# A change to a kernel

A Trainium2 kernel in raw Bass. Each change is traced through the code before it is run; then its result is given, and at the end why.

## The inputs

From the reference program:

~~~python
kernel_name = 'mk_xattn_ffn_d4_seqx_r8_e91ff7'
~~~

The reference program's inputs, by name, type and shape:

~~~text
x: float32 [128, 64, 128]
ctx_1024: float32 [128, 64, 128]
mask_Bx1xSxS2_if1: int32 [128, 1, 64, 64]
mask_Bx1x1xS2_bk0: bool [128, 1, 1, 64]
mask_Bx1xSxS2_ik1: int32 [128, 1, 64, 64]
mask_BxSxS2_ik1: int32 [128, 64, 64]
L0_xattn_W_q: float32 [128, 128]
L0_xattn_b_q: float32 [128]
L0_xattn_W_k: float32 [128, 128]
L0_xattn_b_k: float32 [128]
L0_xattn_W_v: float32 [128, 128]
L0_xattn_b_v: float32 [128]
L0_xattn_W_o: float32 [128, 128]
L0_xattn_b_o: float32 [128]
L0_ffn_gate_w: float32 [128, 8]
L0_ffn_gate_b: float32 [8]
L0_ffn_expert_w: float32 [8, 128, 128]
L0_ffn_expert_b: float32 [8, 128]
L1_xattn_Wq: float32 [128, 128]
L1_xattn_Wk: float32 [128, 128]
L1_xattn_Wv: float32 [128, 128]
L1_xattn_Wo: float32 [128, 128]
L1_xattn_rel_bias: float32 [16, 32]
L1_ffn_gate_w: float32 [2, 128]
L1_ffn_w1: float32 [2, 128, 512]
L1_ffn_b1: float32 [2, 512]
L1_ffn_w2: float32 [2, 512, 128]
L1_ffn_b2: float32 [2, 128]
L1_ffn_sw1: float32 [128, 512]
L1_ffn_sb1: float32 [512]
L1_ffn_sw2: float32 [512, 128]
L1_ffn_sb2: float32 [128]
L2_xattn_Wq: float32 [128, 128]
L2_xattn_bq: float32 [128]
L2_xattn_Wk: float32 [128, 128]
L2_xattn_bk: float32 [128]
L2_xattn_Wv: float32 [128, 128]
L2_xattn_bv: float32 [128]
L2_xattn_Wo: float32 [128, 128]
L2_xattn_bo: float32 [128]
L2_ffn_router_w: float32 [7, 128]
L2_ffn_routing_bias: float32 [7]
L2_ffn_sw1: float32 [352, 128]
L2_ffn_sw2: float32 [128, 352]
L2_ffn_sw3: float32 [352, 128]
L2_ffn_ew1: float32 [7, 352, 128]
L2_ffn_ew2: float32 [7, 128, 352]
L2_ffn_ew3: float32 [7, 352, 128]
L3_xattn_gamma: float32 [128]
L3_xattn_beta: float32 [128]
L3_ffn_Wq: float32 [4, 128, 128]
L3_ffn_bq: float32 [4, 128]
L3_ffn_Wk: float32 [4, 128, 128]
L3_ffn_bk: float32 [4, 128]
L3_ffn_Wv: float32 [4, 128, 128]
L3_ffn_bv: float32 [4, 128]
L3_ffn_Wg1: float32 [128, 128]
L3_ffn_bg1: float32 [128]
L3_ffn_Wg2: float32 [128, 4]
L3_ffn_bg2: float32 [4]
L3_ffn_Wo: float32 [128, 128]
L3_ffn_bo: float32 [128]
~~~

## The kernel

This version passes the check below. Parts that the changes do not touch are left out, as marked.

~~~python
from contextlib import ExitStack
import itertools
import math
import numpy as np
import concourse.bass as bass
from concourse import mybir
ALU = mybir.AluOpType
ACT = mybir.ActivationFunctionType
AX = mybir.AxisListType
F32 = mybir.dt.float32
F32R = mybir.dt.float32r
BF16 = mybir.dt.bfloat16
I32 = mybir.dt.int32
U8 = mybir.dt.uint8
P = 128
S = 64
B2 = 2
H = 16
DH = P // H
RING = 4
# ... lines 21 to 24 left out
def wait(eng, sem, n, last=None):
    if isinstance(n, int):
        if last is not None:
            n = min(n, last)
        if n <= 0:
            return
    eng.wait_ge(sem, n)
# ... lines 32 to 44 left out
def allocate(c, nc, ctx, NT):
    c.nc, c.NT = nc, NT
# ... lines 47 to 52 left out
    c.ident = c.sb("ident", [P, P])
# ... lines 54 to 56 left out
def load_x(c, x_dram, parts, sems, rel=None, first=None):
    NT = c.NT
# ... lines 59 to 61 left out
    with ExitStack() as ctx:
# ... lines 63 to 91 left out
        def _(pool):
            run = chain(pool, made)
            run(pool.memset(c.ident[:, :], 0.0))
            run(pool.affine_select(out=c.ident[:, :], in_=c.ident[:, :], compare_op=ALU.not_equal, fill=1.0,
                                   base=0, pattern=[[-1, P]], channel_multiplier=1))
            run(pool.tensor_copy(c.ident_bf[:, :], c.ident[:, :]))
# ... lines 98 to 137 left out
def spread_relative(sp, rel, spread):
    for b in range(B2):
        sp.dma_start(rel["bias"][S * b:S * b + S, :, :],
                     bass.AP(rel["scratch"].tensor, 0, [[1, S], [2 * S, H], [1, S]])).then_inc(spread, 16)
def split_relative(pool, rel, spread, made):
    bias, high, parts = rel["bias"], rel["high"], rel["parts"]
    pool.wait_ge(spread, 16 * B2)
    pool.tensor_copy(parts[0:S, :, :], bias[0:S, :, :]).then_inc(made, 1)
    pool.tensor_copy(high[S:P, :, :], bias[S:P, :, :]).then_inc(made, 1)
    pool.wait_ge(made, 2)
    pool.tensor_tensor(parts[S:P, :, :], bias[S:P, :, :], high[S:P, :, :], ALU.subtract).then_inc(made, 1)
    pool.wait_ge(made, 3)
class Scales:
# ... lines 151 to 186 left out
    def scalar(self, act):
        c = self.c
        if self.times is not None:
            dst, src, factor = self.times
            act.activation(dst, src, ACT.Copy, scale=factor).then_inc(self.times_made, 1)
# ... lines 192 to 203 left out
        def _(dve):
            scales.vector(dve)
            dve.wait_ge(scales.made, 1)
        @block.scalar
        def _(act):
            scales.scalar(act)
def attention(c, name, sems, w, mask=None, key_mask=False, rel=None, scale=1.0, ctxT=None, q_bias=None, k_bias=None,
# ... lines 211 to 217 stand in the diff
        pb = lambda n, shape: ctx.enter_context(nc.psum_tensor(f"{name}_{n}", shape, F32))
        sem = lambda n: sems(f"{name}_{n}")
        xhat = sb("xhat", [P, RING, P])
        xT = sb("xT", [P, RING, P])
        if moe:
            Wa, Wc = sb("weights_first", [P, RING, B2, 3 * P]), sb("weights_both", [P, RING, B2, 3 * P])
            wa_made, wc_made, stored = sem("wa_made"), sem("wc_made"), sem("stored")
            w_all = w["all"][:, :, :, :].rearrange("p e j n -> p (e j n)")
        ctx_sb = None if moe else sb("ctxT", [P, RING, P])
# ... lines 227 to 229 left out
        On = sb("On", [P, RING, P])
        oT = sb("oT", [P, RING, P])
        less = sb("less_max", [P, 2, H, S])
        PT = sb("probs_T", [P, 2, 8, P])
        Vb = sb("Vblk", [P, RING, B2, 8, 2, DH + 1])
        mx = sb("mx", [P, RING, H])
        rden = sb("rden", [P, RING, H])
        if masked:
            MC = 1 if key_mask else 4
            M_raw = sb("mask_raw", [P, RING, MC, S], U8 if key_mask else I32)
            Mb = sb("mask_bias", [P, RING, MC, S], BF16)
        psS = pb("S", [P, 4, 512])
        psPT = pb("PT", [P, 512])
# ... lines 243 to 249 stand in the diff
        qk_done, qk_kept, v_done, v_kept = sem("qk_done"), sem("qk_kept"), sem("v_done"), sem("v_kept")
        wide_made, mask_made, s_done = sem("wide_made"), sem("mask_made"), sem("s_done")
        max_made, less_made = sem("max_made"), sem("less_made")
        pt0_done, pt1_done, pt0_kept, pt1_kept = sem("pt0_done"), sem("pt1_done"), sem("pt0_kept"), sem("pt1_kept")
        o_done, rden_made, on_made = sem("o_done"), sem("rden_made"), sem("on_made")
        oT_done, oT_kept, y_done = sem("oT_done"), sem("oT_kept"), sem("y_done")
        mask_filled = sem("mask_filled") if key_mask else None
        x_based, x_summed, stats_made, zeroed = sem("x_based"), sem("x_summed"), sem("stats_made"), sem("zeroed")
# ... lines 258 to 272 left out
        def at(i, r, lag):
            u = i - lag
            if not isinstance(u, int) or 0 <= u < NT:
                yield u, (r - lag) % RING
# ... lines 277 to 280 left out
        def _(sp):
            def step(i, r):
# ... lines 283 to 291 left out
                for u, s in at(i, r, 0):
                    if not moe:
                        wait(sp, v_done, u - 3)
                        sp.dma_start(ctx_sb[:, s, :], ctxT[:, bass.ds(u * P, P)]).then_inc(ctx_loaded[s], 16)
# ... lines 296 to 307 left out
            if not moe:
                run_steps(sp, NT, DEPTH, RING, step)
# ... lines 310 to 317 left out
            else:
                for u in range(0, NT, GT):
                    sp.wait_ge(x_summed, u + GT)
# ... lines 321 to 324 left out
        def _(pool):
# ... lines 326 to 332 left out
            def step(i, r):
# ... lines 334 to 337 left out
                if moe:
                    for u, s in at(i, r, 1):
                        wait(pool, xhat_made, u + 1)
                for u, s in at(i, r, 3):
                    wait(pool, qk_kept, u + 1)
# ... lines 343 to 348 left out
                if not moe:
                    for u, s in at(i, r, 0):
                        wait(pool, xT_done, u - 3)
                        scales.ready(pool, u)
                        pool.tensor_scalar(xhat[:, s, :], c.x[:, u, :], c.rstd[:, bass.ds(u, 1)],
                                           c.nmr[:, bass.ds(u, 1)], ALU.mult, ALU.add).then_inc(xhat_made, 1)
# ... lines 355 to 373 left out
            run_steps(pool, NT, DEPTH, RING, step)
# ... lines 375 to 377 left out
        def _(pe):
            def transposed(u, s, half):
                for gj in range(4):
                    h = 8 * half + 2 * gj
                    mm = pe.transpose(psPT[:, P * gj:P * gj + P],
                                      less[:, s % 2, h:h + 2, :].rearrange("p h k -> p (h k)"), c.ident[:, :])
# ... lines 384 to 415 left out
            def weighted(u, s):
                for gj in range(8):
                    for q in (0, 2, 1, 3):
                        rows = slice(32 * q, 32 * q + 32)
                        mm = pe.matmul(psO[rows, 18 * gj:18 * gj + 18], PT[:, s % 2, gj, rows],
                                       Vb[:, s, q // 2, gj].rearrange("p h d -> p (h d)"),
                                       start=gj == 0, stop=True, skip_group_check=True,
                                       tile_position=(0, 32 * q))
                return mm
            def step(i, r):
                if isinstance(i, int) and 2 <= i < 6:
# ... lines 427 to 470 stand in the diff
                    transposed(u, s, 1).then_inc(pt1_done, 1)
            def moe_step(i, r):
                if isinstance(i, int) and 2 <= i < 6:
                    for _ in range(12):
                        pe.matmul(psO[:, 0:P], c.ident_bf[:, :], c.ident_bf[:, :], start=True, stop=True)
                for u, s in at(i, r, 4):
                    wait(pe, qk_kept, u + 2, NT)
                    wait(pe, v_kept, u)
                    for b in range(B2):
                        for h in range(2):
                            mm = pe.matmul(psQKV[S * h:S * h + S, 256 + S * b:256 + S * b + S].rearrange(
# ... lines 482 to 485 left out
                    mm.then_inc(v_done, 1)
                scores(i, r)
                for u, s in at(i, r, 1):
                    wait(pe, xhat_made, u + 1)
                    wait(pe, xT_kept, u)
                    wait(pe, x_summed, u - 6)
# ... lines 492 to 498 stand in the diff
                    transposed(u, s, 0).then_inc(pt0_done, 1)
                for u, s in at(i, r, 2):
                    wait(pe, xT_kept, u + 1)
                    wait(pe, qk_kept, u)
                    wait(pe, v_kept, u - 1)
                    wait(pe, wc_made, u + 1)
                    for o in (0, P):
                        for b in range(B2):
                            mm = pe.matmul(psQKV[:, o + S * b:o + S * b + S], Wc[:, s, b, o:o + P],
                                           xT[:, s, S * b:S * b + S], start=o == 0 and b == 0, stop=True,
                                           skip_group_check=True)
                    mm.then_inc(qk_done, 1)
                for u, s in at(i, r, 6):
                    wait(pe, oT_kept, u)
                    wait(pe, v_kept, u + 1)
                    wait(pe, pt1_kept, u + 1)
                    weighted(u, s).then_inc(o_done, 1)
                for u, s in at(i, r, 7):
# ... lines 517 to 523 stand in the diff
                    transposed(u, s, 1).then_inc(pt1_done, 1)
            run_steps(pe, NT, DEPTH, RING, moe_step if moe else step)
        @block.scalar
# ... lines 527 to 532 stand in the diff
                        _, first_at = nc.values_load_multi_w_load_instructions(
                            moe["at"][0:1, 0, bass.ds(B2 * u, B2)], engines=(mybir.EngineType.Activation,),
                            min_val=0, max_val=3 * 3 * P, skip_runtime_bounds_check_because=IN_RANGE)
                for u, s in at(i, r, 4):
                    if isinstance(u, int) and u == 0:
                        act.wait_ge(zeroed, 3)
                    wait(act, v_done, u + 1)
                    wait(act, o_done, u - 3)
                    for h in range(2):
                        if not moe:
# ... lines 543 to 583 stand in the diff
                    wait(act, wide_made, u - 3)
                    qd, kd = still, flat
                    if moe:
                        for b in range(B2):
                            cols = slice(S * b, S * b + S)
                            act.activation(qd[:, s, cols], psQKV[:, cols], ACT.Identity, scale=scale,
                                           bias=moe["q_bias"][:, bass.ds(B2 * u + b, 1)])
                            last = act.activation(kd[:, s, cols], psQKV[:, P + S * b:P + S * b + S], ACT.Identity,
                                                  bias=moe["k_bias"][:, bass.ds(B2 * u + b, 1)])
                        last.then_inc(qk_kept, 1)
                    elif q_bias is not None:
                        scales.ready(act, u, True)
                        act.activation(qd[:, s, :], psQKV[:, 0:P], ACT.Identity, scale=scale, bias=q_bias)
                        act.activation(kd[:, s, :], psQKV[:, P:2 * P], ACT.Identity, bias=k_bias).then_inc(qk_kept, 1)
                    else:
                        act.activation(qd[:, s, :], psQKV[:, 0:P], ACT.Copy)
                        act.activation(kd[:, s, :], psQKV[:, P:2 * P], ACT.Copy).then_inc(qk_kept, 1)
                if moe:
                    for u, s in at(i, r, 0):
                        act.activation(Wa[:, s, 1, :], w_all[:, bass.ds(first_at[1], 3 * P)], ACT.Copy,
                                       scale=moe["two"][:, 0, bass.ds(B2 * u + 1, 1)]).then_inc(wa_made, 1)
                for u, s in at(i, r, 5):
                    wait(act, pt1_done, u + 1)
                    act.activation(PT[:, s % 2, 4:8, :].rearrange("p g n -> p (g n)"), psPT[:, :], ACT.Exp
                                   ).then_inc(pt1_kept, 1)
                for u, s in at(i, r, 0) if moe else ():
                    wait(act, xT_done, u - 3)
                    act.activation(xhat[:, s, :], c.x[:, u, :], ACT.Identity, bias=c.nmr[:, bass.ds(u, 1)],
                                   scale=c.rstd[:, bass.ds(u, 1)]).then_inc(xhat_made, 1)
            run_steps(act, NT, DEPTH, RING, step)
        @block.vector
        def _(dve):
            if scales:
                scales.vector(dve)
            def step(i, r):
# ... lines 619 to 623 left out
                if moe:
                    for u, s in at(i, r, 1):
# ... lines 626 to 628 left out
                        wait(dve, xT_done, u + 1)
                        wait(dve, v_done, u - 3)
                        dve.tensor_copy(xT[:, s, :], psTY[:, 0:P]).then_inc(xT_kept, 1)
# ... lines 632 to 639 left out
                if moe:
                    for u, s in at(i, r, 1):
                        wait(dve, wa_made, u + 1)
                        for b in range(B2):
                            last = dve.scalar_tensor_tensor(
                                out=Wc[:, s, b, :], in0=w_all[:, bass.ds(second_at[b], 3 * P)],
                                scalar=moe["two"][:, 1, bass.ds(B2 * u + b, 1)], in1=Wa[:, s, b, :],
                                op0=ALU.mult, op1=ALU.add)
# ... lines 648 to 667 stand in the diff
                    for q in chunks_at.get(i, ()):
                        dve.wait_ge(c.landed[q], 16)
                        for t in range(q * CH, q * CH + CH):
                            dve.bn_stats(c.stats[:, t, :], c.x[:, t, :]).then_inc(rest_stats, 1)
                    if i == 8:
                        dve.wait_ge(rest_stats, NT - ready)
                        rest.moments(dve, 0, 0)
# ... lines 675 to 694 left out
            run_steps(dve, NT, DEPTH, RING, step)
            if not moe:
                dve.wait_ge(stats_made, NT)
def linear_attention(c, name, sems, w, mask, scale, ctxT, q_bias, k_bias, v_bias, out_bias, times):
    nc, NT = c.nc, c.NT
    DEPTH = 8
    FILL = 1e-9
    with ExitStack() as ctx:
        sb = lambda n, shape, dt=F32: ctx.enter_context(nc.sbuf_tensor(f"{name}_{n}", shape, dt))
        pb = lambda n, shape: ctx.enter_context(nc.psum_tensor(f"{name}_{n}", shape, F32))
        sem = lambda n: sems(f"{name}_{n}")
        xhat, xT = sb("xhat", [P, RING, P]), sb("xT", [P, RING, P])
        ctx_sb = sb("ctxT", [P, RING, P])
# ... lines 708 to 715 left out
        Q, K, Y = P, 2 * P, P
        ctx_loaded = [sem(f"ctx_loaded{r}") for r in range(RING)]
        mask_loaded = [sem(f"mask_loaded{r}") for r in range(RING)]
        cleared, xhat_made, xT_done, xT_kept = sem("cleared"), sem("xhat_made"), sem("xT_done"), sem("xT_kept")
        v_done, v_kept, qk_done, qk_kept = sem("v_done"), sem("v_kept"), sem("qk_done"), sem("qk_kept")
        wide_made, s_done = sem("wide_made"), sem("s_done")
        filled, w_made, pv_done, pv_kept = sem("filled"), sem("w_made"), sem("pv_done"), sem("pv_kept")
        y_done, x_based, x_summed, stats_made = sem("y_done"), sem("x_based"), sem("x_summed"), sem("stats_made")
        scales = Scales(c, name, sems, times=times)
        def at(i, r, lag):
            u = i - lag
            if not isinstance(u, int) or 0 <= u < NT:
                yield u, (r - lag) % RING
# ... lines 729 to 732 left out
        def _(sp):
            def step(i, r):
                for u, s in at(i, r, 0):
                    wait(sp, qk_done, u - 3)
                    sp.dma_start(ctx_sb[:, s, :], ctxT[:, bass.ds(u * P, P)]).then_inc(ctx_loaded[s], 16)
                    wait(sp, w_made, u - 3)
                    sp.dma_start(M_raw[:, s, :], mask[bass.ds(u * P, P), :]).then_inc(mask_loaded[s], 16)
            run_steps(sp, NT, DEPTH, RING, step)
        @block.gpsimd
        def _(pool):
            pool.memset(Vj[:, :, :], 0.0).then_inc(cleared, 1)
            def step(i, r):
                for u, s in at(i, r, 3):
                    wait(pool, qk_kept, u + 1)
# ... lines 747 to 754 left out
                for u, s in at(i, r, 1):
                    wait(pool, xhat_made, u + 1)
                    pool.tensor_tensor(c.x[:, u, :], c.x[:, u, :], out_bias, ALU.add).then_inc(x_based, 1)
            run_steps(pool, NT, DEPTH, RING, step)
        @block.tensor
        def _(pe):
            def step(i, r):
# ... lines 762 to 775 left out
                for u, s in at(i, r, 2):
                    wait(pe, qk_kept, u)
                for u, s in at(i, r, 1):
                    wait(pe, xhat_made, u + 1)
                    if u == 1:
                        wait(pe, xT_kept, u)
                    pe.transpose(psTQK[:, 0:P], xhat[:, s, :], c.ident[:, :]).then_inc(xT_done, 1)
                for u, s in at(i, r, 6):
                    wait(pe, x_summed, u)
                for u, s in at(i, r, 2):
                    wait(pe, v_kept, u)
                    wait(pe, ctx_loaded[s], turns(u, s))
                    pe.matmul(psVY[:, 0:P], ctx_sb[:, s, :], w["v"][:, 0, :], start=True, stop=True,
                              skip_group_check=True).then_inc(v_done, 1)
                for u, s in at(i, r, 6):
                    if u >= NT - 4:
                        wait(pe, v_kept, NT)
                    wait(pe, pv_kept, u + 1)
                    pe.matmul(psVY[:, Y:Y + P], X[:, s % 2, :], w["o"][:, :], start=True, stop=True,
                              skip_group_check=True).then_inc(y_done, 1)
                for u, s in at(i, r, 2):
                    wait(pe, xT_kept, u + 2, NT)
                    pe.matmul(psTQK[:, K:K + P], w["k"][:, 0, :], ctx_sb[:, s, :], start=True, stop=True,
# ... lines 799 to 801 left out
                for u, s in at(i, r, 5):
                    if u >= NT - 3:
                        wait(pe, v_kept, u + 1)
# ... lines 805 to 813 left out
            run_steps(pe, NT, DEPTH, RING, step)
        @block.scalar
        def _(act):
            scales.scalar(act)
            def step(i, r):
                for u, s in at(i, r, 1):
                    wait(act, xT_done, u + 1)
                    wait(act, qk_done, u - 3)
                    act.activation(xT[:, s, :], psTQK[:, 0:P], ACT.Copy).then_inc(xT_kept, 1)
                for u, s in at(i, r, 0):
                    wait(act, xT_done, u - 3)
                    scales.ready(act, u)
                    act.activation(xhat[:, s, :], c.x[:, u, :], ACT.Identity, bias=c.nmr[:, bass.ds(u, 1)],
                                   scale=c.rstd[:, bass.ds(u, 1)]).then_inc(xhat_made, 1)
                for u, s in at(i, r, 2):
# ... lines 829 to 832 left out
                    act.activation(flat[:, s, :], psTQK[:, Q:Q + P], ACT.Identity, scale=scale, bias=q_bias)
                    act.activation(still[:, s, :], psTQK[:, K:K + P], ACT.Identity, bias=k_bias).then_inc(qk_kept, 1)
                for u, s in at(i, r, 5):
                    wait(act, pv_done, u + 1)
                    wait(act, y_done, u - 1)
                    act.activation(X[:, s % 2, :].rearrange("p (b n) -> p b n", b=B2), psX[:, :, 0:S], ACT.Copy
                                   ).then_inc(pv_kept, 1)
            run_steps(act, NT, DEPTH, RING, step)
        @block.vector
        def _(dve):
            scales.vector(dve)
            def step(i, r):
# ... lines 845 to 852 left out
                for u, s in at(i, r, 6):
                    wait(dve, y_done, u + 1)
                    wait(dve, x_based, u + 1)
                    dve.tensor_tensor(c.x[:, u, :], psVY[:, Y:Y + P], c.x[:, u, :], ALU.add).then_inc(x_summed, 1)
                for u, s in at(i, r, 2):
                    wait(dve, v_done, u + 1)
                    wait(dve, y_done, u - 3)
# ... lines 860 to 865 left out
                    dve.tensor_tensor(diagonal, by_head(psVY[:, 0:P]), by_head(v_bias), ALU.add).then_inc(v_kept, 1)
                for u, s in at(i, r, 7):
                    wait(dve, x_summed, u + 1)
                    dve.bn_stats(c.stats[:, u, :], c.x[:, u, :]).then_inc(stats_made, 1)
            run_steps(dve, NT, DEPTH, RING, step)
            dve.wait_ge(stats_made, NT)
def prepare_relu(c, name, sems, w1, w2, ob, gate, gd):
    nc = c.nc
    with ExitStack() as ctx:
# ... lines 875 to 879 left out
        def _(act):
            act.activation(w1[1], w1[0], ACT.Copy).then_inc(hi_made, 1)
            scales.scalar(act)
            act.activation(w2[1], w2[0], ACT.Copy).then_inc(hi_made, 1)
# ... lines 884 to 899 left out
def products(pe, out, whi, wlo, xhi, xlo, first=True, last=True):
    pe.matmul(out, whi, xlo, start=first, stop=False, skip_group_check=True)
    pe.matmul(out, wlo, xhi, start=False, stop=False, skip_group_check=True)
    return pe.matmul(out, whi, xhi, start=False, stop=last, skip_group_check=True)
GT = 4
N4 = GT * P
class Front:
    def __init__(self, c, name, ctx, sems, extra=0):
        nc = c.nc
        self.c = c
        self.xhat = ctx.enter_context(nc.sbuf_tensor(name + "_xhat", [P, 2, GT, P + extra], F32))
        self.xh = ctx.enter_context(nc.sbuf_tensor(name + "_xh", [P, 2, N4], F32R))
        self.xl = ctx.enter_context(nc.sbuf_tensor(name + "_xl", [P, 2, N4], F32R))
        self.psT = ctx.enter_context(nc.psum_tensor(name + "_psT", [P, N4], F32))
        self.xhat_made, self.xT_done = sems(name + "_xhat_made"), sems(name + "_xT_done")
        self.hi_made, self.lo_made = sems(name + "_xh_made"), sems(name + "_xl_made")
    def vector_norm(self, dve, u, s):
        wait(dve, self.xT_done, u - 1)
        for k in range(GT):
            t = u * GT + k
            last = dve.tensor_scalar(self.xhat[:, s, k, :], self.c.x[:, t, :], self.c.rstd[:, bass.ds(t, 1)],
                                     self.c.nmr[:, bass.ds(t, 1)], ALU.mult, ALU.add)
        last.then_inc(self.xhat_made, 1)
    def scalar_norm(self, act, u, s):
        wait(act, self.xT_done, u - 1)
        for k in range(GT):
            t = u * GT + k
            last = act.activation(self.xhat[:, s, k, :], self.c.x[:, t, :], ACT.Identity,
                                  bias=self.c.nmr[:, bass.ds(t, 1)], scale=self.c.rstd[:, bass.ds(t, 1)])
        last.then_inc(self.xhat_made, 1)
    def tensor_transpose(self, pe, u, s):
        wait(pe, self.xhat_made, u + 1)
        wait(pe, self.lo_made, u)
        for k in range(GT):
            last = pe.transpose(self.psT[:, P * k:P * k + P], self.xhat[:, s, k, :], self.c.ident[:, :])
        last.then_inc(self.xT_done, 1)
    def scalar_hi(self, act, u, s):
        wait(act, self.xT_done, u + 1)
        act.activation(self.xh[:, s, :], self.psT[:, :], ACT.Copy).then_inc(self.hi_made, 1)
# ... lines 939 to 942 left out
    def at(i, r, lag):
        u = i - lag
        if not isinstance(u, int) or 0 <= u < NG:
            yield u, (r - lag) % 2
# ... lines 947 to 957 left out
def gate_logits(c, name, sems, gate, bias, E, r):
    nc, NT, NG = c.nc, c.NT, c.NT // GT
    with ExitStack() as ctx:
        xT = ctx.enter_context(nc.sbuf_tensor(name + "_xT", [P, 2, N4], F32))
        wide = ctx.enter_context(nc.sbuf_tensor(name + "_wide", [P, WIDE], F32))
        rowsT = ctx.enter_context(nc.sbuf_tensor(name + "_rowsT", [P, 2, P], F32))
        psT = ctx.enter_context(nc.psum_tensor(name + "_psT", [P, 2, N4], F32))
# ... lines 965 to 976 left out
        def _(pool):
            widen(pool, wide, gate, E, widened)
            pool.iota(r.xhat[:, :, P:P + 1].bitcast(I32), pattern=[[P, NT], [0, 1]], base=0,
# ... lines 980 to 988 left out
        def _(act):
            for u in range(NG):
                if u == NG // 2:
                    act.wait_ge(w_landed, 16)
                    act.activation(r.shared_hi[:, 0, :], staged[:, :], ACT.Copy).then_inc(w_hi, 1)
                for k in range(GT - 1):
                    t = u * GT + k
                    act.activation(r.xhat[:, t, 0:P], c.x[:, t, :], ACT.Identity, bias=c.nmr[:, t:t + 1],
                                   scale=c.rstd[:, t:t + 1]).then_inc(normed, 1)
        @block.tensor
        def _(pe):
            pe.wait_ge(widened, 2)
            for i in range(NG + 3):
                for u, s in group(i, 1):
                    wait(pe, kept, u - 1)
                    for k in range(GT):
# ... lines 1005 to 1008 left out
                        pe.transpose(psT[:, s, P * k:P * k + P], r.xhat[:, u * GT + k, 0:P], c.ident[:, :]
# ... lines 1010 to 1014 left out
                for u, s in group(i, 3):
                    wait(pe, r_kept, u + 1)
                    pe.transpose(psL[:, u, :], rowsT[:, s, :], c.ident[:, :]).then_inc(l_done, 1)
        @block.vector
        def _(dve):
            for i in range(NG + 3):
                for u, s in group(i, 0):
                    t = u * GT + GT - 1
                    dve.tensor_scalar(r.xhat[:, t, 0:P], c.x[:, t, :], c.rstd[:, t:t + 1], c.nmr[:, t:t + 1],
# ... lines 1024 to 1033 left out
            dve.tensor_tensor(c.logits[:, :, 0:E],
                              psL[:, :, :].rearrange("p u (k e) -> p (u k) e", e=WIDE)[:, :, 0:E],
                              bias.unsqueeze(1).broadcast_to([P, NT, E]), ALU.add).then_inc(l_kept, 1)
# ... lines 1037 to 1045 left out
def chosen_gates(c, name, sems, k, gate, bias, expert_w, expert_b, rel, E=8, THRESHOLD=0.1):
    nc, NT, NG = c.nc, c.NT, c.NT // GT
    CT = P // E
    CG, NC = CT // GT, NT // CT
    STEPS = NG + 8
    with ExitStack() as ctx:
# ... lines 1052 to 1054 left out
        xhat, xT, red = sb("xhat", [P, 2, GT, P]), sb("xT", [P, 2, N4]), sb("red", [P, 2, CT])
        psT = ctx.enter_context(nc.psum_tensor(name + "_psT", [P, 2, N4], F32))
# ... lines 1057 to 1087 left out
        def _(pool):
            widen(pool, wide, gate, E, widened)
            pool.memset(k.eb[:, :, :], 0.0).then_inc(cleared, 1)
            for u in range(NG):
# ... lines 1092 to 1094 left out
                for j in range(GT // 2, GT):
                    t = u * GT + j
                    pool.tensor_scalar(xhat[:, s, j, :], c.x[:, t, :], c.rstd[:, t:t + 1], c.nmr[:, t:t + 1],
# ... lines 1098 to 1102 left out
        def _(act):
            scales.scalar(act)
            for i in range(STEPS):
                for u, s in group(i, 0):
                    wait(act, turned, (u - 1) * GT)
                    scales.ready(act, u)
                    for j in range(GT // 2):
                        t = u * GT + j
                        act.activation(xhat[:, s, j, :], c.x[:, t, :], ACT.Identity, bias=c.nmr[:, t:t + 1],
                                       scale=c.rstd[:, t:t + 1]).then_inc(normed, 1)
                for u, s in group(i, 2):
                    wait(act, kept, u + 1)
                    act.activation(k.xh[:, u * N4:u * N4 + N4], xT[:, s, :], ACT.Copy).then_inc(hi_made, 1)
                for u, s in group(i, 2):
                    wait(act, r_done, u + 1)
                    wait(act, l_done, u - 1)
                    act.activation(rowsT[:, s, :], psR[:, 0:P], ACT.Copy).then_inc(r_kept, 1)
# ... lines 1120 to 1123 left out
                for q in chunk(i, CG + 4):
                    wait(act, less_made, q + 1)
                    act.activation(logits(q), logits(q), ACT.Exp).then_inc(ex_made, 1)
                for q in chunk(i, CG + 7):
                    wait(act, wT_done, q + 1)
                    act.activation(k.wT[:, q, :], psW[:, 0:P], ACT.Copy).then_inc(wT_kept, 1)
        @block.tensor
        def _(pe):
            for i in range(STEPS):
                for u, s in group(i, 1):
                    wait(pe, kept, u - 1)
                    for j in range(GT):
# ... lines 1136 to 1139 left out
                        pe.transpose(psT[:, s, P * j:P * j + P], xhat[:, s, j, :], c.ident[:, :]).then_inc(turned, 1)
# ... lines 1141 to 1156 left out
        def _(dve):
            scales.vector(dve)
            run = chain(dve, gates)
            for i in range(STEPS):
# ... lines 1161 to 1173 left out
                for q in chunk(i, CG + 3):
                    L, R = logits(q), red[:, q % 2, :]
                    wait(dve, l_done, (q + 1) * CG)
                    dve.tensor_tensor(L, psL[:, q, :].rearrange("p (t e) -> p t e", e=WIDE)[:, :, 0:E],
                                      bias.unsqueeze(1).broadcast_to([P, CT, E]), ALU.add).then_inc(added, 1)
# ... lines 1179 to 1199 left out
def soft_moe(c, name, sems, k, later, E=8, HALF=4):
    nc, NT = c.nc, c.NT
    NP, CT = NT // 2, P // E
    with ExitStack() as ctx:
        sem = lambda n: sems(f"{name}_{n}")
        psA = ctx.enter_context(nc.psum_tensor(name + "_psA", [P, 2, HALF, P], F32))
        psD = ctx.enter_context(nc.psum_tensor(name + "_psD", [P, 4, HALF, P], F32))
        psB = ctx.enter_context(nc.psum_tensor(name + "_psB", [P, 2, GT, P], F32))
        parts = ctx.enter_context(nc.sbuf_tensor(name + "_parts", [P, 4, HALF, P], F32))
# ... lines 1209 to 1236 left out
        def _(act):
            for t in range(NT):
                wait(act, a_done, t + 1)
                wait(act, totalled, t // 2 - 1)
                for j in range(HALF):
                    last = act.activation(parts[:, t % 4, j, :], psA[:, t % 2, j, :], ACT.Copy,
                                          scale=c.logits[:, t, HALF + j:HALF + j + 1])
                last.then_inc(parts_made, 1)
# ... lines 1245 to 1294 left out
def routed_relu(c, name, sems, gd, w1, b1, w2, out_bias, sorted_x=None, HC=4):
    nc, NT, NG = c.nc, c.NT, c.NT // GT
    UNITS = 3 * HC
    with ExitStack() as ctx:
        f = Front(c, name, ctx, sems)
        sb = lambda n, shape, dt=F32: ctx.enter_context(nc.sbuf_tensor(f"{name}_{n}", shape, dt))
        pb = lambda n, shape: ctx.enter_context(nc.psum_tensor(f"{name}_{n}", shape, F32))
# ... lines 1302 to 1306 left out
        psD, psH, psY, psO = pb("D", [P, N4]), pb("H", [P, 2, N4]), pb("Y", [P, 2, N4]), pb("O", [P, N4])
# ... lines 1308 to 1310 left out
        used, y_done, y_kept, o_done = sem("used"), sem("y_done"), sem("y_kept"), sem("o_done")
# ... lines 1312 to 1316 left out
        at = steps_of(NG)
# ... lines 1318 to 1325 left out
        def _(pe):
# ... lines 1327 to 1333 left out
            def step(i, r):
                for q in range(UNITS):
# ... lines 1336 to 1348 left out
                    for u, s in at(i, r, 2):
                        if q < 3:
                            second(u, s, q + UNITS - 3)
                        if q == 4:
# ... lines 1353 to 1357 left out
                            mm.then_inc(o_done, 1)
# ... lines 1359 to 1367 left out
        def _(act):
            def step(i, r):
                for q in range(UNITS):
# ... lines 1371 to 1377 left out
                    for u, s in at(i, r, 2):
                        if q == 2:
                            wait(act, used, u * UNITS + UNITS)
                            wait(act, o_done, u - 1)
                            act.activation(ysb[:, s, :], psY[:, s, :], ACT.Identity, bias=out_bias).then_inc(y_kept, 1)
                    for u, s in at(i, r, 0):
                        if q == 0:
                            wait(act, f.xT_done, u - 1)
                        for k in ((0,), (1, 2), (), (3,))[q] if q < 4 else ():
                            t = u * GT + k
                            last = act.activation(f.xhat[:, s, k, :], c.x[:, t, :], ACT.Identity,
                                                  bias=c.nmr[:, bass.ds(t, 1)], scale=c.rstd[:, bass.ds(t, 1)])
                            if k == GT - 1:
                                last.then_inc(f.xhat_made, 1)
# ... lines 1392 to 1417 left out
        def _(dve):
            def step(i, r):
                for q in range(UNITS):
# ... lines 1421 to 1429 left out
                    for u, s in at(i, r, 2):
                        if q == 7:
                            wait(dve, o_done, u + 1)
# ... lines 1433 to 1441 left out
                    for u, s in at(i, r, 1):
                        for at_q, dst, src in ((0, eh, f.xh), (1, el, f.xl)):
                            if q == at_q:
                                last = dve.scalar_tensor_tensor(out=dst[:, s, 0, :], in0=psD[:, :], scalar=0.0,
                                                                in1=src[:, s, :], op0=ALU.is_le, op1=ALU.mult)
                                if q == 1:
                                    last.then_inc(split0, 1)
# ... lines 1449 to 1469 left out
    nc, NT = c.nc, c.NT
# ... lines 1471 to 1479 left out
        before, one = sb("before", [P, P], BF16), sb("one", [P, P], BF16)
# ... lines 1481 to 1576 left out
def swiglu(c, name, sems, r, IP, E):
    nc, NT = c.nc, c.NT
# ... lines 1579 to 1583 left out
    with ExitStack() as ctx:
        f = Front(c, name, ctx, sems, 1)
        sb = lambda n, shape, dt=F32: ctx.enter_context(nc.sbuf_tensor(f"{name}_{n}", shape, dt))
        pb = lambda n, shape: ctx.enter_context(nc.psum_tensor(f"{name}_{n}", shape, F32))
# ... lines 1588 to 1593 left out
        psA, psG, psY, psO = pb("A", [P, 2, N4]), pb("G", [P, 2, N4]), pb("Y", [P, 2, N4]), pb("O", [P, N4])
        a_done, a_kept, h_made = sem("a_done"), sem("a_kept"), sem("h_made")
        hh_made, hl_made, used = sem("hh_made"), sem("hl_made"), sem("used")
        y_kept, o_done, o_kept = sem("y_kept"), sem("o_done"), sem("o_kept")
# ... lines 1598 to 1603 left out
        at = steps_of(NG)
# ... lines 1605 to 1741 left out
        def _(dve):
            def step(i, r_):
# ... lines 1744 to 1768 left out
                for m, u, s in shared_at(i, r_, 4):
                    wait(dve, o_done, u + 1)
                    for k in range(GT):
                        t = m * GT + k
                        last = dve.scalar_tensor_tensor(out=c.x[:, t, :], in0=psO[:, P * k:P * k + P],
# ... lines 1774 to 1833 left out
def gather_attention(c, name, sems, r, ctx_dram, ctxT, mask, gamma, beta, scale):
    nc, NT = c.nc, c.NT
# ... lines 1836 to 1840 left out
    LAST = 20
    with ExitStack() as octx:
        o_all = octx.enter_context(nc.sbuf_tensor(name + "_o_all", [P, NT, P + 1], F32))
        with ExitStack() as ctx:
            sb = lambda n, shape, dt=F32: ctx.enter_context(nc.sbuf_tensor(f"{name}_{n}", shape, dt))
            pb = lambda n, shape: ctx.enter_context(nc.psum_tensor(f"{name}_{n}", shape, F32))
            sem = lambda n: sems(f"{name}_{n}")
            xhat, xT = sb("xhat", [P, RING, P]), sb("xT", [P, RING, P])
# ... lines 1849 to 1857 left out
            psX, psS, psP, psO = (pb("X", [P, 2, 512]), pb("S", [P, 2, 512]), pb("P", [P, 2, 512]),
# ... lines 1859 to 1862 left out
            x_summed, x_stats, scales_made = sem("x_summed"), sem("x_stats"), sem("scales_made")
            xhat_made, xT_done, xT_kept = sem("xhat_made"), sem("xT_done"), sem("xT_kept")
            mb_made, s_done, max_made = sem("mb_made"), sem("s_done"), sem("max_made")
            p_made, pT_done, pT_kept, o_done = sem("p_made"), sem("pT_done"), sem("pT_kept"), sem("o_done")
# ... lines 1867 to 1898 left out
            def at(i, lag):
                if 0 <= i - lag < NT:
                    yield i - lag, (i - lag) % RING
# ... lines 1902 to 2120 left out
def mixture_gates(c, name, sems, wg1, bg1, wg2, bg2, bias_w, moe, scale, E=4, TOP_K=2):
    nc, NT = c.nc, c.NT
    NB = B2 * NT
    with ExitStack() as ctx:
        sb = lambda n, shape, dt=F32: ctx.enter_context(nc.sbuf_tensor(f"{name}_{n}", shape, dt))
        pb = lambda n, shape: ctx.enter_context(nc.psum_tensor(f"{name}_{n}", shape, F32))
        sem = lambda n: sems(f"{name}_{n}")
        mean_of, every, mean_rstd, earlier, place = (moe[n] for n in ("mean_of", "every", "mean_rstd", "earlier",
                                                                       "place"))
# ... lines 2130 to 2134 left out
        at, last, first = sb("at", [NB, E]), sb("last", [NB, 1]), sb("first", [NB, 1])
# ... lines 2136 to 2185 left out
            run(dve.tensor_copy(moe["at"][:, :, :].rearrange("p j b -> p (j b)"), psA[:, 0:2 * NB]))
# ... lines 2187 to 2240 left out
    NT = c.NT
# ... lines 2242 to 2308 left out
                   "bias": sb("rel_bias", [P, H, S]), "high": sb("rel_high", [P, H, S], F32R),
# ... lines 2310 to 2367 left out
                   "earlier": sb("earlier", [B2 * NT, E, E]), "place": sb("place", [B2 * NT, E])}
# ... lines 2369 to 2503 left out
    I = inp["L2_ffn_sw1"].shape[0]
# ... lines 2505 to 2525 left out
~~~

## The check

Each version is built for the chip and then run in the instruction-level simulator with its race detector on. The run must end, and the outputs must be finite and agree with the reference within bounds. A version can fail by a data race, a semaphore race, a deadlock, NaN or inf, wrong values, a read of memory that it has not written, or a refusal by the build. The simulator fills memory that was never written with NaN and refuses most reads of bytes that still belong to an earlier tile.

## Change 1, to the kernel above

~~~diff
--- before.py
+++ after.py
@@ -211,7 +211,8 @@
               v_bias_col=None, out_bias=None, moe=None, out=None, late=(), times=None, ready=None, gates=None,
               split=None):
     nc, NT = c.nc, c.NT
-    DEPTH = 8
+    LAST = 7 if moe else 8
+    DEPTH = LAST + 1
     masked = mask is not None
     with ExitStack() as ctx:
         sb = lambda n, shape, dt=F32: ctx.enter_context(nc.sbuf_tensor(f"{name}_{n}", shape, dt))
@@ -243,7 +244,9 @@
         psTY = pb("TY", [P, 512])
         psQKV = pb("QKV", [P, 512])
         psO = pb("O", [P, 512])
-        ON, Y = 256, 256
+        psV = psQKV[:, 256:384] if moe else psTY[:, 128:256]
+        psOnT = psO[:, 256:384] if moe else psTY[:, 256:384]
+        psY = psTY[:, 256:384] if moe else psO[:, 256:384]
         ctx_loaded = [] if moe else [sem(f"ctx_loaded{r}") for r in range(RING)]
         mask_loaded = [sem(f"mask_loaded{r}") for r in range(RING)] if masked else []
         xhat_made, xT_done, xT_kept = sem("xhat_made"), sem("xT_done"), sem("xT_kept")
@@ -427,44 +430,46 @@
                     for _ in range(12):
                         pe.matmul(psO[:, 0:P], c.ident_bf[:, :], c.ident_bf[:, :], start=True, stop=True)
                 for u, s in at(i, r, 4):
-                    wait(pe, qk_kept, u + 2, NT)
+                    wait(pe, xT_kept, u + 3, NT)
+                    wait(pe, oT_kept, u - 3)
                     wait(pe, v_kept, u)
-                    pe.matmul(psQKV[:, 256:384], ctx_sb[:, s, :], w["v"][:, 0, :], start=True, stop=True,
+                    pe.matmul(psV, ctx_sb[:, s, :], w["v"][:, 0, :], start=True, stop=True,
                               skip_group_check=True).then_inc(v_done, 1)
                 scores(i, r)
                 for u, s in at(i, r, 6):
                     wait(pe, on_made, u)
-                    wait(pe, oT_kept, u - 1)
+                    wait(pe, x_summed, u - 2)
                     wait(pe, v_kept, u + 1)
                     wait(pe, pt1_kept, u + 1)
                     weighted(u, s).then_inc(o_done, 1)
-                for u, s in at(i, r, 7):
-                    wait(pe, on_made, u + 1)
-                    wait(pe, oT_kept, u)
-                    pe.transpose(psO[:, ON:ON + P], On[:, s, :], c.ident[:, :]).then_inc(oT_done, 1)
-                for u, s in at(i, r, 1):
-                    wait(pe, xhat_made, u + 1)
-                    wait(pe, xT_kept, u)
-                    wait(pe, x_summed, u - 6)
-                    pe.transpose(psTY[:, 0:P], xhat[:, s, :], c.ident[:, :]).then_inc(xT_done, 1)
                 for u, s in at(i, r, 5):
                     wait(pe, less_made, u + 1)
                     wait(pe, pt1_kept, u)
                     transposed(u, s, 0).then_inc(pt0_done, 1)
+                for u, s in at(i, r, 7):
+                    wait(pe, on_made, u + 1)
+                    wait(pe, oT_kept, u)
+                    wait(pe, v_kept, u + 4, NT)
+                    pe.transpose(psOnT, On[:, s, :], c.ident[:, :]).then_inc(oT_done, 1)
+                for u, s in at(i, r, 1):
+                    wait(pe, xhat_made, u + 1)
+                    wait(pe, xT_kept, u)
+                    wait(pe, oT_kept, u - 6)
+                    wait(pe, v_kept, u - 2)
+                    pe.transpose(psTY[:, 0:P], xhat[:, s, :], c.ident[:, :]).then_inc(xT_done, 1)
                 for u, s in at(i, r, 2):
                     wait(pe, xT_kept, u + 1)
                     wait(pe, qk_kept, u)
-                    wait(pe, v_kept, u - 1)
                     wait(pe, ctx_loaded[s], turns(u, s, 16))
                     pe.matmul(psQKV[:, 0:P], w["q"][:, 0, :], xT[:, s, :], start=True, stop=True,
                               skip_group_check=True)
                     pe.matmul(psQKV[:, P:2 * P], w["k"][:, 0, :], ctx_sb[:, s, :], start=False, stop=True,
                               skip_group_check=True).then_inc(qk_done, 1)
-                for u, s in at(i, r, 7):
+                for u, s in at(i, r, 8):
                     wait(pe, oT_kept, u + 1)
-                    wait(pe, xT_kept, u + 7, NT)
+                    wait(pe, on_made, u + 2, NT)
                     wait(pe, x_summed, u)
-                    pe.matmul(psTY[:, Y:Y + P], oT[:, s, :], w["o"][:, :], start=True, stop=True,
+                    pe.matmul(psY, oT[:, s, :], w["o"][:, :], start=True, stop=True,
                               skip_group_check=True).then_inc(y_done, 1)
                 for u, s in at(i, r, 5):
                     wait(pe, pt0_kept, u + 1)
@@ -492,7 +497,7 @@
                     pe.transpose(psTY[:, 0:P], xhat[:, s, :], c.ident[:, :]).then_inc(xT_done, 1)
                 for u, s in at(i, r, 7):
                     wait(pe, on_made, u + 1)
-                    pe.transpose(psO[:, ON:ON + P], On[:, s, :], c.ident[:, :]).then_inc(oT_done, 1)
+                    pe.transpose(psOnT, On[:, s, :], c.ident[:, :]).then_inc(oT_done, 1)
                 for u, s in at(i, r, 5):
                     wait(pe, less_made, u + 1)
                     wait(pe, pt1_kept, u)
@@ -517,7 +522,7 @@
                     wait(pe, oT_kept, u + 1)
                     wait(pe, xT_kept, u + 7, NT)
                     wait(pe, x_summed, u)
-                    pe.matmul(psTY[:, Y:Y + P], oT[:, s, :], w["o"][:, :], start=True, stop=True,
+                    pe.matmul(psY, oT[:, s, :], w["o"][:, :], start=True, stop=True,
                               skip_group_check=True).then_inc(y_done, 1)
                 for u, s in at(i, r, 5):
                     wait(pe, pt0_kept, u + 1)
@@ -527,6 +532,12 @@
         def _(act):
             if scales:
                 scales.scalar(act)
+            def first_exp(i, r):
+                for u, s in at(i, r, 5):
+                    wait(act, o_done, u - 1)
+                    wait(act, pt0_done, u + 1)
+                    act.activation(PT[:, s % 2, 0:4, :].rearrange("p g n -> p (g n)"), psPT[:, :], ACT.Exp
+                                   ).then_inc(pt0_kept, 1)
             def step(i, r):
                 if moe:
                     for u, s in at(i, r, 0):
@@ -543,41 +554,42 @@
                             for b in range(B2):
                                 last = act.activation(
                                     Vb[S * h:S * h + S, s, b, :, h, 0:DH],
-                                    psQKV[S * b:S * b + S, 256:384].rearrange(
+                                    psV[S * b:S * b + S, :].rearrange(
                                         "p (g h d) -> p h g d", g=8, h=2)[:, h], ACT.Copy)
                             continue
                         last = act.activation(
                             Vb[S * h:S * h + S, s, :, :, h, 0:DH],
-                            psQKV[S * h:S * h + S, 256:384].rearrange("p (b g d) -> p b g d", b=B2, g=8), ACT.Copy)
+                            psV[S * h:S * h + S, :].rearrange("p (b g d) -> p b g d", b=B2, g=8), ACT.Copy)
                     last.then_inc(v_kept, 1)
                 if moe:
                     for u, s in at(i, r, 0):
                         wait(act, wc_made, u - 3)
                         act.activation(Wa[:, s, 0, :], w_all[:, bass.ds(first_at[0], 3 * P)], ACT.Copy,
                                        scale=moe["two"][:, 0, bass.ds(B2 * u, 1)])
+                if not moe:
+                    first_exp(i, r)
                 for u, s in at(i, r, 7):
                     wait(act, oT_done, u + 1)
+                    if not moe:
+                        wait(act, xT_done, u + 7, NT)
                     wait(act, y_done, u - 3)
                     if moe:
                         for b in range(B2):
-                            last = act.activation(oT[:, s, S * b:S * b + S], psO[:, ON + S * b:ON + S * b + S],
+                            last = act.activation(oT[:, s, S * b:S * b + S], psOnT[:, S * b:S * b + S],
                                                   ACT.Identity, bias=moe["v_bias"][:, bass.ds(B2 * u + b, 1)])
                         last.then_inc(oT_kept, 1)
                     elif v_bias_col is not None:
-                        act.activation(oT[:, s, :], psO[:, ON:ON + P], ACT.Identity, bias=v_bias_col
+                        act.activation(oT[:, s, :], psOnT, ACT.Identity, bias=v_bias_col
                                        ).then_inc(oT_kept, 1)
                     else:
-                        act.activation(oT[:, s, :], psO[:, ON:ON + P], ACT.Copy).then_inc(oT_kept, 1)
+                        act.activation(oT[:, s, :], psOnT, ACT.Copy).then_inc(oT_kept, 1)
                 if not moe:
                     for u, s in at(i, r, 1):
                         wait(act, xT_done, u + 1)
                         wait(act, qk_done, u - 3)
                         act.activation(xT[:, s, :], psTY[:, 0:P], ACT.Copy).then_inc(xT_kept, 1)
-                for u, s in at(i, r, 5):
-                    wait(act, o_done, u - 1)
-                    wait(act, pt0_done, u + 1)
-                    act.activation(PT[:, s % 2, 0:4, :].rearrange("p g n -> p (g n)"), psPT[:, :], ACT.Exp
-                                   ).then_inc(pt0_kept, 1)
+                if moe:
+                    first_exp(i, r)
                 for u, s in at(i, r, 2):
                     wait(act, qk_done, u + 1)
                     wait(act, s_done, u - 3)
@@ -648,20 +660,22 @@
                         last.then_inc(wc_made, 1)
                 for u, s in at(i, r, 6):
                     wait(dve, o_done, u + 1)
-                    wait(dve, oT_kept if not moe else oT_done, u if not moe else u - 3)
+                    wait(dve, oT_done, u - 3)
+                    if not moe:
+                        wait(dve, y_done, u - 1)
                     Ov = psO[:, 0:144].rearrange("p (h d) -> p h d", d=DH + 1)
                     dve.reciprocal(rden[:, s, :].unsqueeze(2), Ov[:, :, DH:DH + 1]).then_inc(rden_made, 1)
                     wait(dve, rden_made, u + 1)
                     dve.tensor_tensor(On[:, s, :].rearrange("p (h d) -> p h d", d=DH), Ov[:, :, 0:DH],
                                       rden[:, s, :].unsqueeze(2).broadcast_to([P, H, DH]), ALU.mult
                                       ).then_inc(on_made, 1)
-                for u, s in at(i, r, 7):
+                for u, s in at(i, r, LAST):
                     wait(dve, y_done, u + 1)
                     if out_bias is not None:
                         wait(dve, x_based, u + 1)
-                    dve.tensor_tensor(c.x[:, u, :], psTY[:, Y:Y + P], c.x[:, u, :], ALU.add).then_inc(x_summed, 1)
+                    dve.tensor_tensor(c.x[:, u, :], psY, c.x[:, u, :], ALU.add).then_inc(x_summed, 1)
                 if not moe:
-                    for u, s in at(i, r, 7):
+                    for u, s in at(i, r, LAST):
                         wait(dve, x_summed, u + 1)
                         dve.bn_stats(c.stats[:, u, :], c.x[:, u, :]).then_inc(stats_made, 1)
                 if ready and isinstance(i, int):
~~~

### Trace

1. Hunks in order.
 - DEPTH: `LAST = 7 if moe else 8`, `DEPTH = LAST + 1`.
 - Views: `ON, Y` are replaced by `psV`, `psOnT`, `psY`. Without moe, V and OnT sit in bank `psTY` and Y in bank `psO`. With moe, all three keep their old places.
 - PE `step`: new waits, new order, Y at lag 8.
 - `moe_step`: the views by name only.
 - ACT: `first_exp` is factored out and runs before the oT copy without moe. The V and oT copies read the new views, and the oT copy gains a wait on `xT_done`.
 - DVE: the waits before the reciprocal change, and the sum and `bn_stats` move to `LAST`.

2. moe path. `psV` = `psQKV[:, 256:384]`, `psOnT` = `psO[:, 256:384]` and `psY` = `psTY[:, 256:384]` are the old columns. DEPTH stays 8, `first_exp` keeps its old place through `if moe: first_exp(i, r)`, and the DVE wait `oT_done, u - 3` is the old moe one. Nothing changes there.

3. Who touches bank `psTY` without moe? PE writes V(i-4), then OnT(i-7), then xT(i-1) in step i. All readers are ACT copies. The Trainium skill's PSUM page makes any overlap of two engines in one bank and quadrant an error, so each PE write needs every earlier ACT read finished, and each ACT read must not meet a later PE write.

4. V in a middle step, i=20, u=16. The waits are `xT_kept` 19 (tile 18, the last xT written in step 19), `oT_kept` 13 (tile 12, OnT of step 19), and `v_kept` 16 (tile 15). Every earlier write of the bank has been read.

5. OnT in step 20, u=13. `wait(pe, v_kept, u + 4, NT)` is 17, so V(16) from this step has been read. `oT_kept` 13 covers tile 12. xT(18) was covered at V.

6. xT in step 20, u=19. `v_kept` 17 and `xT_kept` 19 hold, but `oT_kept, u - 6` is 13, which leaves OnT(13), just written, unread. Can ACT read OnT(13) while PE writes xT(19)? The ACT copy has `wait(act, xT_done, u + 7, NT)` = 20, which is the transpose of tile 19. The read comes after the write. The next PE write is V(17) in step 21, which waits for `oT_kept` 14 and `xT_kept` 20, so both reads finish first.

7. Ends of this bank. For i below 4 only xT is written and `xT_kept, u` orders it. At i=4, V(0) waits `xT_kept` 3, and xT(3) then waits `v_kept` 1. At i=NT+1, V(NT-3) waits `xT_kept` clamped to NT. From i=NT+4 only OnT remains: `v_kept` clamps to NT and `oT_kept, u` covers its predecessor. No gap.

8. Bank `psO` without moe. PE writes weighted(i-6), then Y(i-8), and DVE reads. At i=20 weighted(14) waits `on_made` 14 (tile 13) and `x_summed, u - 2` = 12, tile 11, which is the Y of step 19. Y(12) waits `x_summed` 12 and `on_made, u + 2` = 14, which does not cover tile 14. Could DVE read O(14) during Y(12)? DVE has `wait(dve, y_done, u - 1)` = 13, the increment of Y(12). It reads afterwards, and TensorE matmuls complete in program order.

9. DVE then reads Y(12) after `y_done` 13. The next PE write is weighted(15), waiting for `on_made` 15 and `x_summed` 13, so both reads are done. At the head, tiles 0 and 1 have no Y in steps 6 and 7, and waits of -1 and 0 return early. Tile 2 at i=8 waits `y_done` 1. At the tail, i=NT+6, Y(NT-2) waits `on_made` clamped to NT, which covers the last weighted. The warm-up matmuls into `psO` run in steps 2 to 5, before any DVE read.

10. Accumulation flags. Weighted uses `start=gj == 0` per quadrant, and its group finishes before Y issues. Y is one matmul with start=True in columns 256:384. V and the transposes are single writes. A cleared bit leaves data intact, so no sum is lost. The warm-up bits in `psO` are cleared by gj=0.

11. Bank `psQKV` now holds Q and K only. QK(u) keeps `qk_kept, u`, so dropping `v_kept, u - 1` loses nothing.

12. SBUF rings. oT(u) is overwritten after `y_done` u-3, which is Y(u-4). On(u) waits `oT_done` u-3, which is transpose u-4; the old wait on `oT_kept` served bank `psO`, which OnT has left. `ctx_sb` reloads after `v_done` u-3. PT waits `o_done` u-1 for two slots. All cover the slot's former tile. Y(u) reads oT after `oT_kept` u+1.

13. Deadlock through the new order? At step 20 ACT does V(16), exp(15), oT(13), xT(19). Exp needs `pt0_done` 16, issued by PE before OnT. PE's OnT needs `v_kept` 17, which is ACT's first item. ACT's oT needs `xT_done` 20, whose PE transpose needs only ACT items already done. PE's QK(18) needs `xT_kept` 19, from step 19. PE's Y(12) needs `oT_kept` 13, from step 19. The half-1 transposes need `pt0_kept` 16, and exp now precedes oT. No cycle.

14. DVE waits for Y(12) before O(14), while PE must pass the `less_made` 16 wait for tile 15 first. Is that made later in the same DVE step? Some DVE lines are left out. The old step made DVE wait at lag 7 for a Y issued after that same PE wait, and this block directly followed the reciprocal one, so in that passing code less_max of tile 15 cannot have come after it in step 20. Coming before it, or a step earlier, is harmless.

15. At i=8 DVE runs `rest.moments` after waiting for Y(0). PE reaches Y(0) after xT(7), needing `xhat_made` 8. The old step needed Y(1) behind the same transpose, so no new dependency on the late moments appears.

16. DEPTH 9 is not a multiple of RING. `run_steps` is left out, so whether it rounds its lead cannot be read. It takes DEPTH and RING as separate arguments. This is the one open risk. The last sum at lag 8 needs NT+8 steps, which DEPTH=9 matches under the old relation of 8 to lag 7.

17. Operands. Each view is 128 fp32 columns inside one bank, read by ACT or DVE. The sum reads one PSUM input with one SBUF input. `psV[S * b:...]` slices a view, legal for an access pattern. No printed line still uses `ON` or `Y` in this function.

18. Forecast: a pass. The riskiest access is xT written beside the unread OnT in `psTY`, closed by `wait(act, xT_done, u + 7, NT)`. Its twin in `psO` is closed by `wait(dve, y_done, u - 1)`. The residual doubt is the unseen `run_steps`.

Verdict before the run: it passes the check (chance of passing: 86 in 100).

### Result

The version passed the check. It also gave the right result on a Trainium2 chip.

## Why change 1 passed

A near version failed with a data race:

~~~text
PsumBankConflict: PSUM bank conflict (core 0): Activation READ(L0a_TY) and the earlier PE WRITE(L0a_TY) both use PSUM bank 5, partitions 0-31, and nothing orders them: the earlier instruction is PE instruction #250 and engine Activation is only synchronized with PE instructions through #249.
Prior Instruction I-1539 :  PE Matmult wait:S[L0a_v_kept]>=4 out=[dt.float32@L0a_TY_set:[[512, 128], [1, 128]]] in=[dt.float32@ident_set:[[128, 128], [1, 128]], dt.float32@L0a_xhat_set+256:[[512, 128], [1, 128]]] start_tensor_calc=True stop_tensor_calc=True is_transpose=True tile_size=(128, 128) tile_position=(0, 0)  update:S[L0a_xT_done]++1
[cut]
~~~

From that version to this one:

~~~diff
--- before.py
+++ after.py
@@ -571,4 +571,6 @@
                 for u, s in at(i, r, 7):
                     wait(act, oT_done, u + 1)
+                    if not moe:
+                        wait(act, xT_done, u + 7, NT)
                     wait(act, y_done, u - 3)
                     if moe:
~~~

The tightest place is bank `psTY` without moe. In one step PE writes V, then `psOnT`, then the next xT at `psTY[:, 0:P]`. Of the reads of OnT the transpose of xT waits only for those in `wait(pe, oT_kept, u - 6)`, so it can start while the OnT just written is still unread. The copy into `oT` is kept safe by `wait(act, xT_done, u + 7, NT)`: ACT reads only after that transpose. The next PE write, V, waits `oT_kept, u - 3` and `xT_kept, u + 3`, so it follows both reads.

The near version lacks just that wait. Its message names a PE Matmult with `v_kept>=4`, `L0a_xhat_set+256` and an update of `xT_done`. That is the transpose of tile 6 in step 7: `u - 2` = 4, slot 2. The reader is named only as Activation READ(L0a_TY); it is likely the `oT` copy of tile 0. With only `oT_done` >= 1, ACT is synchronized through #249, likely the OnT transpose, while #250 is the transpose of xT. The present version requires `xT_done` >= 7 there, which is #250's increment.

The deciding rule is in the message, and the Trainium skill's PSUM page states it too: two engines in one bank and quadrant need an order, even at disjoint columns. On a chip the page gives `PSUM_COLLISION` and mostly wrong data for colliding reads. The near version on a chip: not run.

The trace in hindsight. The forecast was right. Step 6 decided it: it found OnT(13) unread while xT(19) is written, and closed it with `xT_done` 20. The same formula gives 7 for tile 0, the pair in the near version's message. Step 8 closes the twin risk in `psO`: DVE waits `y_done` 13 before reading O(14). Steps 14 and 15 rested on left-out DVE and moments lines and argued from the old order. Step 16 left `run_steps` open for a DEPTH of 9. The pass settles these doubts for this kernel in the simulator, and the separate chip run gave the right result.

To carry over. When PSUM outputs are moved so that one bank holds several tiles written at different lags, check each reader against the later writes its producer may already issue to that bank, not only against its own producer; a wait on the producer's last write before the gap can order the read after it.
